# Two-layer graph transformer with edge attention over 200,000 edges

A Trainium2 kernel in raw Bass, and a series of changes to it. Each change is traced through the code, then its result is given.

Node features stay in `x_all` as 49 tiles of 128 rows, and each layer turns them into query and key/value tables in DRAM. A preamble normalises the tiles (`early`), counts node degrees with one-hot matmuls accumulated in `counts`, and adds the degree term before writing the first tables. Edges are then taken in 196 chunks of 1024: key/value rows are gathered, queries are spread by one-hot matmul, and exponentials of clipped scores weight messages that are summed into `acc` per 128-row window, with a window starting at every 64 rows. `node_tile` reads `acc` and finishes each layer; a general path replaces the chunk loop when the edge order is irregular. Every engine has a `Lane` queue with its own completion counter, each DMA adds 16 to a named counter, and `after` lists become semaphore waits placed ahead of the instruction.

## The inputs

The reference program's inputs, by name, type and shape:

~~~text
x: float32 [6250, 128]
src: int32 [200000]
dst: int32 [200000]
L0_gnn_Wq: float32 [2, 128, 128]
L0_gnn_bq: float32 [2, 128]
L0_gnn_Wk: float32 [2, 128, 128]
L0_gnn_bk: float32 [2, 128]
L0_gnn_Wv: float32 [2, 128, 128]
L0_gnn_bv: float32 [2, 128]
L0_gnn_Wo: float32 [2, 128, 128]
L0_gnn_bo: float32 [2, 128]
L0_gnn_Wpos: float32 [2, 128, 128]
L0_gnn_bpos: float32 [2, 128]
L0_gnn_Wdeg: float32 [2, 1, 128]
L0_gnn_bdeg: float32 [2, 128]
L0_gnn_ln1_g: float32 [2, 128]
L0_gnn_ln1_b: float32 [2, 128]
L0_gnn_ln2_g: float32 [2, 128]
L0_gnn_ln2_b: float32 [2, 128]
L0_gnn_W1: float32 [2, 128, 512]
L0_gnn_b1: float32 [2, 512]
L0_gnn_W2: float32 [2, 512, 128]
L0_gnn_b2: float32 [2, 128]
~~~

## The kernel

This version passes the check below. Parts that the changes do not touch are left out, as marked.

~~~python
from contextlib import ExitStack
import concourse.bass as bass
from concourse import mybir
ALU = mybir.AluOpType
ACT = mybir.ActivationFunctionType
AX_X = mybir.AxisListType.X
F32 = mybir.dt.float32
I32 = mybir.dt.int32
BF16 = mybir.dt.bfloat16
U8 = mybir.dt.uint8
P = 128
N, D, H, L, FF, E = 6250, 128, 8, 2, 512, 200000
HD = D // H
NT = -(-N // P)
NP = NT * P
LAST = N - (NT - 1) * P
T = 8
CH = T * P
NC = -(-E // CH)
EP = NC * CH
HALF = P // 2
NW = (N - 1) // HALF + 1
QROWS = (NW - 1) * HALF + P
MW = D + H
FC = FF // P
QKV = 3 * D
FAR = 1 << 14
OUTSIDE = 255
LIMIT = 50.0
EPS = 1e-5
RING_KV = 4
WORK = 5
LAG = 1
EARLY = 2
CPT = -(-P * E // (N * CH))
HG = 32
HEAD_START = 8
OUT_TILES = 6
NEWTON = 3
RSQRT_MAGIC = float(0x5F3759DF)
class Counter:
    def __init__(self, sem):
        self.sem, self.value = sem, 0
class Lane:
    def __init__(self, done):
        self.done, self.queue, self.seen = done, [], {}
        self.before, self.regular, self.general = self.queue, [], []
    def done_point(self):
        return self.done, self.done.value
    def wait(self, *points):
        for counter, value in points:
            if self.seen.get(counter, 0) < value:
                self.seen[counter] = value
                self.queue.append(lambda e, s=counter.sem, v=value: e.wait_ge(s, v))
    def do(self, instruction, *args, after=(), **kw):
        self.wait(*after)
        self.done.value += 1
        self.queue.append(lambda e: instruction(*args, **kw).then_inc(self.done.sem, 1))
        return self.done, self.done.value
    def part(self, last, instruction, *args, after=(), **kw):
        if last:
            return self.do(instruction, *args, after=after, **kw)
        self.wait(*after)
        self.queue.append(lambda e: instruction(*args, **kw))
    def dma(self, counter, start, *args, after=(), **kw):
        self.wait(*after)
        counter.value += 16
        self.queue.append(lambda e: start(*args, **kw).then_inc(counter.sem, 16))
        return counter, counter.value
    def play(self, engine, irregular):
        for step in self.before:
            step(engine)
        is_irregular = engine.value_load(irregular, min_val=0, max_val=2 * NC)
        with engine.If(is_irregular == 0):
            for step in self.regular:
                step(engine)
        with engine.Else():
            for step in self.general:
                step(engine)
class Ring:
    def __init__(self, buffers):
        self.buffers, self.free, self.turn = buffers, [()] * len(buffers), 0
    def take(self):
        i = self.turn % len(self.buffers)
        self.turn += 1
        free, self.free[i] = self.free[i], None
        assert free is not None, "the buffer is still held"
        return i, self.buffers[i], free
def graph_transformer(nc, x, src, dst, Wq, bq, Wk, bk, Wv, bv, Wo, bo, Wpos, bpos, Wdeg, bdeg,
                      ln1_g, ln1_b, ln2_g, ln2_b, W1, b1, W2, b2, out):
    with ExitStack() as ctx:
        def sb(name, shape, dt=F32):
            return ctx.enter_context(nc.sbuf_tensor(name, shape, dt))
        def counter(name):
            return Counter(ctx.enter_context(nc.semaphore(name)))
        kv_table = [nc.dram_tensor(f"kv_table{l}", [NP, 2 * D], F32).ap() for l in range(L)]
        q_table = [nc.dram_tensor(f"q_table{l}", [QROWS, D], F32).ap() for l in range(L)]
        rel_table = nc.dram_tensor("rel_table", [EP], U8).ap()
        win_table = nc.dram_tensor("win_table", [NW, 2], I32).ap()
# ... lines 100 to 144 left out
        def carve(size):
            nonlocal n_bufs
            n_bufs += size
            return scratch[:, n_bufs - size:n_bufs]
# ... lines 149 to 153 left out
        in_acc = NW * MW // QKV
        def qkv_early(lo, hi):
            mem, first = (accf, 0) if lo < in_acc else (scratch, in_acc)
            return mem[:, (lo - first) * QKV:(hi - first) * QKV].rearrange("p (j n) -> p j n", n=QKV)
# ... lines 158 to 167 left out
        src_hi = hist[:, 2 * n_lo + 3 * n_hi:2 * n_lo + 3 * n_hi + NC * T]
        src_digits = [hist[:, 2 * i * NC * T:2 * (i + 1) * NC * T].bitcast(I32) for i in range(2)]
        by_chunk = sb("by_chunk", [1, 8, NC])
        first_i, last_i, base_i = (by_chunk[:, i, :].bitcast(I32) for i in range(3))
        base = by_chunk[:, 3, :]
        one_row = by_chunk[:, 4:8, :]
        psum = ctx.enter_context(nc.psum_tensor("psum", [P, 8, 512], F32))
        q_edge_ring = Ring([psum[:, 2 * i:2 * i + 2, :].rearrange("p b n -> p (b n)") for i in range(2)])
        sum_ring = Ring([psum[:, 4, 0:MW]])
        node_ring = Ring([psum[:, 5 + i, :] for i in range(3)])
        early_ring = Ring([psum[:, i, :] for i in range(5)])
        sp, pe, act, dve, pool = (Lane(counter(n)) for n in ("sp_done", "pe_done", "act_done", "dve_done", "pool_done"))
        c_const = counter("weights_in")
        c_x = counter("x_in")
        c_src, c_src_any = counter("src_in"), counter("src_in_any_order")
        c_dst, c_bounds = counter("dst_in"), counter("bounds_in")
        c_rel_out = counter("rel_out")
        c_q_out, c_kv_out = ([counter(f"{n}_out{i}") for i in range(WORK)] for n in ("q", "kv"))
        c_tables = [counter(f"first_tables_out{i}") for i in range(4)]
        c_zero = counter("zero_rows_out")
        c_win = counter("win_table_out")
        g_in, g_rows = counter("general_in"), counter("general_gathered")
        g_dve, g_pe, g_act = (counter(f"general_{n}") for n in ("dve", "pe", "act"))
        c_kv = [counter(f"gathered{i}") for i in range(RING_KV)]
        c_rel = [counter(f"rel_in{i}") for i in range(2)]
        c_qwin = [counter(f"q_win_in{i}") for i in range(2)]
        c_self = [counter(f"self_in{i}") for i in range(WORK)]
        c_xin = [counter(f"x_again{i}") for i in range(WORK)]
        c_out = [counter(f"out{i}") for i in range(WORK)]
        x_full = x[0:(NT - 1) * P, :].rearrange("(j p) f -> p j f", p=P)
        pad_x = dve.do(nc.vector.memset, x_all[:, NT - 1, :], 0.0)
        src_any_in = sp.dma(c_src_any, nc.sync.dma_start, src_idx[:], src.rearrange("(p k) -> p k", p=P))
        sp.dma(c_x, nc.sync.dma_start, x_all[:, 0:NT - 1, :], x_full)
        x_in = sp.dma(c_x, nc.sync.dma_start, x_all[0:LAST, NT - 1, :], x[(NT - 1) * P:N, :], after=[pad_x])
        def const(to, what):
            sp.dma(c_const, nc.sync.dma_start, to, what, allow_slow_non_contiguous=True)
        for l in range(L):
            for i, (W, b) in enumerate(((Wq, bq), (Wk, bk), (Wv, bv))):
# ... lines 206 to 230 left out
        for t_, off in ((ident, 0), (down, -HALF), (up, HALF)):
            shapes_in = pool.do(nc.gpsimd.affine_select, out=t_[:], in_=ones[:], pattern=[[1, P]], compare_op=ALU.is_equal, fill=0.0, base=-off,
                channel_multiplier=-1, after=[a])
        part_p = dve.do(nc.vector.tensor_tensor, wz[:, 0:P], iota[:], ident[:], ALU.mult, after=[iota_in, shapes_in])
        part_in = dve.do(nc.vector.tensor_reduce, part[:], wz[:, 0:P], AX_X, ALU.add, after=[part_p])
        neg_part_in = dve.do(nc.vector.tensor_scalar, neg_part[:], part[:], -1.0, None, ALU.mult, after=[part_in])
        pool.do(nc.gpsimd.memset, small[:, 0:1], EPS)
        small_in = pool.do(nc.gpsimd.memset, small[:, 1:2], 1.5)
        zero_in = pool.do(nc.gpsimd.memset, zero_rows[:], 0.0)
        for l in range(L):
            zeros_out = act.dma(c_zero, nc.scalar.dma_start, q_table[l][NP:QROWS, :], zero_rows[:], after=[zero_in])
        a = pool.do(nc.gpsimd.iota, win_rows[:, :, 0], pattern=[[HALF, NW]], base=0, channel_multiplier=0)
        b = pool.do(nc.gpsimd.iota, win_rows[:, :, 1], pattern=[[1, NW]], base=0, channel_multiplier=0)
        win_out = act.dma(c_win, nc.scalar.dma_start, win_table.rearrange("(a w) b -> a w b", a=1), win_rows[:], after=[a, b])
        def ws(slot):
            w = work[:, slot, :]
            f = {"row": w[:, 0:P], "col": w[:, P:2 * P], "g": w[:, 2 * P:2 * P + 4 * P], "qkv": w[:, 5 * P:5 * P + QKV]}
            o = 5 * P + QKV
            return f, w[:, o:o + MW], w[:, o + MW:o + MW + 32]
        a = dve.do(nc.vector.tensor_scalar, src_digits[0], src_idx[:], HALF - 1, None, ALU.bitwise_and, after=[src_any_in])
        b = dve.do(nc.vector.tensor_scalar, src_digits[1], src_idx[:], HALF.bit_length() - 1, None, ALU.logical_shift_right, after=[src_any_in])
        a = dve.do(nc.vector.tensor_copy, src_lo, src_digits[0], after=[a])
        digits_in = dve.do(nc.vector.tensor_copy, src_hi, src_digits[1], after=[b])
        dst_i = src_idx[:].rearrange("p (c t) -> p c t", t=T)
        dst_in = act.dma(c_dst, nc.scalar.dma_start, dst_i, dst.rearrange("(c p t) -> p c t", p=P, t=T), after=[digits_in])
        counts = psum[0:HALF, 6, 0:NP // HALF]
        n_steps = NC * T // HG
        def histogram():
            for s in range(n_steps):
                _, lo, lo_free = lo_ring.take()
                i, hi, hi_free = hi_ring.take()
                g = slice(s * HG, (s + 1) * HG)
                a = dve.do(nc.vector.tensor_tensor, lo, src_lo[:, g].unsqueeze(1).to_broadcast([P, HALF, HG]), iota_rep[:, 0:HALF, :], ALU.is_equal,
                    after=[digits_in, rep_in, *lo_free])
                a = dve.do(nc.vector.tensor_tensor, hi, src_hi[:, g].unsqueeze(1).to_broadcast([P, NP // HALF, HG]), iota_rep, ALU.is_equal,
                    after=[*hi_free])
                for k in range(HG):
                    b = pe.part(k == HG - 1, nc.tensor.matmul, counts, lo[:, :, k], hi[:, :, k],
                                start=s == 0 and k == 0, stop=s == n_steps - 1 and k == HG - 1, after=[a])
                lo_ring.free[i] = hi_ring.free[i] = [b]
                yield b
        h_steps = histogram()
        for _ in range(HEAD_START):
            next(h_steps)
        s1 = dve.do(nc.vector.tensor_scalar, w_qkv[:, :, 0:D], w_qkv[:, :, 0:D], HD ** -0.5, None, ALU.mult, after=[weights_in])
        s2 = dve.do(nc.vector.tensor_scalar, b_qkv[:, :, 0:D], b_qkv[:, :, 0:D], HD ** -0.5, None, ALU.mult, after=[weights_in])
        weights_in = dve.do(nc.vector.tensor_tensor, cols[:, :, 6:7], cols[:, :, 0:1], cols[:, :, 1:2], ALU.add, after=[weights_in, s1, s2])
        a = dve.do(nc.vector.tensor_scalar, work[:, 0, 0:P], ones[:], cols[:, 0, 7:8], None, ALU.mult, after=[weights_in, shapes_in])
        wz_sum = pe.do(nc.tensor.matmul, psum[:, 7, 0:QKV], work[:, 0, 0:P], w_qkv[:, 0, :], start=True, stop=True, after=[a])
        def rsqrt(v, y, t, after):
            a = dve.do(nc.vector.tensor_scalar, t.bitcast(I32), v.bitcast(I32), 1, None, ALU.logical_shift_right, after=after)
            a = dve.do(nc.vector.tensor_scalar, y.bitcast(I32), t.bitcast(I32), -1.0, RSQRT_MAGIC, ALU.mult, ALU.add, after=[a])
            for _ in range(NEWTON):
                if v.shape[1] == 1:
                    a = dve.do(nc.vector.tensor_scalar, t, y, y, v, ALU.mult, ALU.mult, after=[a])
                else:
                    a = dve.do(nc.vector.tensor_tensor, t, y, y, ALU.mult, after=[a])
                    a = dve.do(nc.vector.tensor_tensor, t, t, v, ALU.mult, after=[a])
                a = dve.do(nc.vector.tensor_scalar, t, t, -0.5, 1.5, ALU.mult, ALU.add, after=[a])
                a = dve.do(nc.vector.tensor_tensor, y, y, t, ALU.mult, after=[a])
            return a
# ... lines 292 to 303 left out
        def chunk_windows():
            shift = HALF.bit_length() - 1
            a = dve.do(nc.vector.tensor_scalar, window[:], first_i, shift, None, ALU.logical_shift_right, after=[bounds_in])
            a = dve.do(nc.vector.tensor_scalar, base_i, window[:], shift, None, ALU.logical_shift_left, after=[a])
            a = dve.do(nc.vector.tensor_copy, base, base_i, after=[a])
            windows_in = a
            a = dve.do(nc.vector.tensor_tensor, passes[:], last_i, base_i, ALU.subtract, after=[a])
            a = dve.do(nc.vector.tensor_scalar, passes[:], passes[:], P.bit_length() - 1, None, ALU.logical_shift_right, after=[a])
            wide = one_row[:, 0, :]
            a = dve.do(nc.vector.tensor_copy, wide, passes[:], after=[a])
            b = dve.do(nc.vector.tensor_scalar, passes[:], wide, 1.0, None, ALU.add, after=[a])
            a = dve.do(nc.vector.tensor_scalar, one_row[:, 1, :], wide, 1.0, None, ALU.add, after=[a])
            c = dve.do(nc.vector.tensor_reduce, one_row[:, 2, 0:1], one_row[:, 1, :], AX_X, ALU.add, after=[a])
            steps_in = dve.do(nc.vector.tensor_copy, steps[:], one_row[:, 2, 0:1], after=[c])
            turns = range(CPT + LAG, NC, CPT)
            late_row = one_row[:, 3, 0:len(turns)]
            d = dve.do(nc.vector.tensor_scalar, late_row, iota[0:1, 0:len(turns)], float(P), float(P), ALU.mult, ALU.add, after=[iota_in])
            d = dve.do(nc.vector.tensor_tensor, late_row, first_i[:, CPT + LAG:NC:CPT], late_row, ALU.is_lt, after=[bounds_in, d])
            d = dve.do(nc.vector.tensor_reduce, one_row[:, 2, 1:2], late_row, AX_X, ALU.add, after=[d])
            d = dve.do(nc.vector.scalar_tensor_tensor, out=one_row[:, 2, 2:3], in0=one_row[:, 2, 0:1], scalar=-float(NC),
                       in1=one_row[:, 2, 1:2], op0=ALU.add, op1=ALU.add, after=[c, d])
            plan_in = dve.do(nc.vector.tensor_copy, irregular[:], one_row[:, 2, 2:3], after=[d])
            a = b
            i, ps, free = early_ring.take()
            a = pe.do(nc.tensor.matmul, ps[:, 0:NC], ones[0:1, :], base, start=True, stop=True, after=[a, shapes_in, *free])
            whole = src_idx[:].bitcast(F32)
            a = dve.do(nc.vector.tensor_tensor, whole.rearrange("p (c t) -> p c t", t=T), dst_i,
                       ps[:, 0:NC].unsqueeze(2).to_broadcast([P, NC, T]), ALU.subtract, after=[a, dst_in])
            early_ring.free[i] = [a]
            rel_in = dve.do(nc.vector.tensor_scalar, rel[:].rearrange("p c t -> p (c t)"), whole, float(OUTSIDE), None, ALU.min, after=[a])
            rel_out = act.dma(c_rel_out, nc.scalar.dma_start, rel_table.rearrange("(c p t) -> p c t", p=P, t=T), rel[:],
                allow_slow_non_contiguous=True, after=[rel_in])
            src_in = act.dma(c_src, nc.scalar.dma_start, src_idx[:].rearrange("p (c t) -> p c t", t=T),
                             src.rearrange("(c p t) -> p c t", p=P, t=T), after=[rel_in])
            return windows_in, steps_in, plan_in, rel_in, rel_out, src_in
        qkv_early_in = [None] * NT
        def transposed(xhat, ring, hT, after, g_col, b_col):
            i, ps, free = ring.take()
            a = pe.do(nc.tensor.transpose, ps[:, 0:P], xhat, ident[:], after=[*after, shapes_in, *free])
            yield
            a = act.do(nc.scalar.activation, hT, ps[:, 0:P], ACT.Identity, scale=g_col, bias=b_col, after=[a, weights_in])
            ring.free[i] = [a]
            yield a
        work_free = [[wz_in]] + [[] for _ in range(WORK - 1)]
        work_turn = [0]
        def take_work():
            s = work_turn[0] % WORK
            work_turn[0] += 1
            return s, work_free[s]
        def early(j):
            s, free = take_work()
            f, _, _ = ws(s)
            a = act.do(nc.scalar.activation, f["row"], x_all[:, j, :], ACT.Identity, scale=rstd0[:, j:j + 1], bias=shift0[:, j:j + 1],
                       after=[stats0, *free])
            yield
            for a in transposed(f["row"], early_ring, f["col"], [a], cols[:, 0, 2:3], cols[:, 0, 3:4]):
                yield
            i, ps, free = early_ring.take()
            pe.part(False, nc.tensor.matmul, ps[:, 0:P], w_pos[:, 0, :], f["col"], start=True, stop=False, after=[a, *free])
            a = pe.do(nc.tensor.matmul, ps[:, 0:P], ident[:], f["col"], start=False, stop=True)
            yield
            a = act.do(nc.scalar.activation, f["row"], ps[:, 0:P], ACT.Identity, bias=cols[:, 0, 6:7], after=[a])
            early_ring.free[i] = [a]
            yield
            i, ps, free = early_ring.take()
            a = pe.do(nc.tensor.matmul, ps[:, 0:QKV], f["row"], w_qkv[:, 0, :], start=True, stop=True, after=[a, *free])
            yield
            row = qkv_early(j, j + 1)[:, 0, :]
            a = act.do(nc.scalar.copy, row, ps[:, 0:QKV], after=[a])
            early_ring.free[i] = [a]
            work_free[s] = [a]
            qkv_early_in[j] = pool.do(nc.gpsimd.tensor_tensor, row, row, b_qkv[:, 0, :], ALU.add, after=[a])
        def pipeline(generators, width, between=None):
            waiting, active = list(generators), []
            while waiting or active:
                if waiting and len(active) < width:
                    active.append(waiting.pop(0))
                active = [g for g in active if next(g, True) is not True]
                if between is not None:
                    next(between, None)
        chunk_points = []
        def beside():
            for n, _ in enumerate(h_steps):
                if n == n_steps // 3:
                    chunk_points.extend(chunk_windows())
                yield
                yield
        pipeline([early(j) for j in range(NT)], WORK - 1, beside())
        windows_in, steps_in, plan_in, rel_in, rel_out, src_in = chunk_points
        for _ in h_steps:
            pass
        hist_done = (pe.done, pe.done.value)
        dw = [deg_w[:, i * NT:(i + 1) * NT] for i in range(5)]
        valid, deg, dev, sq, one = dw[0], dw[1], dw[2], dw[3], dw[4]
        a = pool.do(nc.gpsimd.affine_select, out=valid, in_=ones[:, 0:NT], pattern=[[-P, NT]], compare_op=ALU.is_ge,
                                              fill=0.0, base=N - 1, channel_multiplier=-1, after=[shapes_in, part_in])
        halves = stat[0:HALF, 12 * NT:14 * NT]
        b = dve.do(nc.vector.tensor_copy, halves, counts, after=[hist_done])
        halves = halves.rearrange("p (j h) -> p j h", h=2)
        pe.part(False, nc.tensor.matmul, psum[:, 7, 0:NT], ident[0:HALF, :], halves[:, :, 0], start=True, stop=False, after=[b])
        hist_done = pe.do(nc.tensor.matmul, psum[:, 7, 0:NT], up[0:HALF, :], halves[:, :, 1], start=False, stop=True)
        b = dve.do(nc.vector.scalar_tensor_tensor, out=deg, in0=psum[:, 7, 0:NT], scalar=1.0, in1=valid, op0=ALU.add, op1=ALU.mult, after=[a, hist_done, part_in])
        a = dve.do(nc.vector.tensor_reduce, one[:, 0:1], deg, AX_X, ALU.add, after=[b])
        total = psum[:, 7, 0:1]
        a = pe.do(nc.tensor.matmul, total, ones[:], one[:, 0:1], start=True, stop=True, after=[a])
# ... lines 409 to 417 left out
        a = dve.do(nc.vector.tensor_scalar, deg_z[:], dev, one[:, 7:8], None, ALU.mult, after=[a])
        a = pe.do(nc.tensor.transpose, psum[0:NT, 7, 0:P], deg_z[:], ident[:], after=[a])
        deg_in = dve.do(nc.vector.tensor_copy, deg_zT[:], psum[0:NT, 7, 0:P], after=[a])
        node_ring.free = [[deg_in]] * 3
        def qkv_tile(l, j, s, xpT, after, ring):
            f, _, _ = ws(s)
            i, ps, free = ring.take()
            a = pe.do(nc.tensor.matmul, ps[:, 0:QKV], xpT, w_qkv[:, l, :], start=True, stop=True, after=[*after, *free])
            yield
            a = dve.do(nc.vector.tensor_tensor, f["qkv"], ps[:, 0:QKV], b_qkv[:, l, :], ALU.add, after=[a])
            ring.free[i] = [a]
            rows_ = slice(j * P, (j + 1) * P)
            kv = sp.dma(c_kv_out[s], nc.sync.dma_start, kv_table[l][rows_, :], f["qkv"][:, D:QKV], after=[a])
            q = sp.dma(c_q_out[s], nc.sync.dma_start, q_table[l][rows_, :], f["qkv"][:, 0:D])
            work_free[s] = [q, kv]
            kv_out[l].append(kv)
            q_out[l].append(q)
        q_out, kv_out = [[], []], [[], []]
        starts = [*range(0, in_acc, OUT_TILES), *range(in_acc, NT, OUT_TILES)]
        queues = (sp, nc.sync.dma_start), (act, nc.scalar.dma_start)
        for to, cols_, points, slots in ((kv_table[0], slice(D, QKV), kv_out[0], c_tables[0:2]), (q_table[0], slice(0, D), q_out[0], c_tables[2:4])):
            for n, (lo, hi) in enumerate(zip(starts, [*starts[1:], NT])):
                for j in range(lo, hi):
                    row = qkv_early(j, j + 1)[:, 0, cols_]
                    last = dve.do(nc.vector.scalar_tensor_tensor, out=row, in0=wz[:, cols_], scalar=deg_z[:, j:j + 1], in1=row,
                                  op0=ALU.mult, op1=ALU.add, after=[deg_in, wz_in, qkv_early_in[j]])
                lane, start = queues[n % 2]
                points.append(lane.dma(slots[n % 2], start, to[lo * P:hi * P, :].rearrange("(j p) n -> p j n", p=P),
                                       qkv_early(lo, hi)[:, :, cols_], after=[last]))
            points[:] = points[-2:]
        before_edges = [*q_out[0], *kv_out[0], last, rel_out, hist_done, plan_in, act.done_point()]
        acc_zero = dve.do(nc.vector.memset, accf, 0.0, after=before_edges)
        lanes = (sp, pe, act, dve, pool)
        for lane in lanes:
            lane.wait(plan_in, steps_in)
        early_free = [p for r in early_ring.free for p in r]
        scratch_free = before_edges
        counters = [v for v in (*[lane.done for lane in lanes], *c_q_out, *c_kv_out, *c_kv, *c_rel, *c_qwin, *c_self, *c_xin, *c_out)]
        snapshot = ([v.value for v in counters], [dict(lane.seen) for lane in lanes], [list(w) for w in work_free],
                    [list(f) for f in node_ring.free], work_turn[0])
        kv_free, rel_free, qwin_free, att_free = [], [], [], []
        prod_free, ok_free, acc_cleared = [], [], []
        acc_in, state = {}, {}
        def begin(queues):
            values, seen, free, node_free, turn = snapshot
            for v, value in zip(counters, values):
                v.value = value
            for lane, s_, queue in zip(lanes, seen, queues):
                lane.seen, lane.queue = dict(s_), queue
            for b in range(WORK):
                work_free[b] = list(free[b])
            work_turn[0] = turn
            node_ring.free = [list(f) for f in node_free]
            for r in (q_edge_ring, sum_ring, onehot_ring, onehotT_ring, msg_ring):
                r.free, r.turn = [early_free + scratch_free] * len(r.buffers), 0
            kv_free[:] = [[hist_done]] * RING_KV
            rel_free[:], qwin_free[:], att_free[:] = [[], []], [[], []], [[], []]
            prod_free[:], ok_free[:], acc_cleared[:] = scratch_free, [], []
            acc_in["last"] = acc_zero
            del q_out[1][:], kv_out[1][:]
            state.clear()
        def load_rel(c):
            b = c % 2
            r = sp.dma(c_rel[b], nc.sync.dma_start, rel_b[:, b, :], rel_table[c * CH:(c + 1) * CH].partition_broadcast(P),
                       after=[rel_out, *rel_free[b]])
            state[c] = {"rel": r}
        def load_queries(l, c):
            b = c % 2
            def q_load():
                w = nc.sync.value_load(window[0:1, c:c + 1], min_val=0, max_val=NW - 1)
                return nc.sync.dma_start(q_win[:, b, :], q_table[l][bass.ds(w * HALF, P), :])
            state[c]["q"] = sp.dma(c_qwin[b], q_load, after=[windows_in, zeros_out, *q_out[l], *qwin_free[b]])
        def gather(l, c):
            k = c % RING_KV
            pool.wait(src_in, *kv_out[l], *kv_free[k])
            for t in range(T):
                g = pool.dma(c_kv[k], nc.gpsimd.indirect_dma_start, kv_ring[:, k, t, :], None, kv_table[l],
                    bass.IndirectOffsetOnAxis(ap=src_idx[:, c * T + t:c * T + t + 1], axis=0))
            state.setdefault(("g", c), g)
            state[("g", c)] = g
        def exp_and_ln():
            act.queue.append(lambda e: e.preload_act_table_set("natural_log_exp_and_others"))
        def onehot(c):
            i, s_, free = onehot_ring.take()
            a = dve.do(nc.vector.tensor_tensor, s_, rel[:, c, :].unsqueeze(2).to_broadcast([P, T, P]), iota[:].unsqueeze(1).to_broadcast([P, T, P]),
                ALU.is_equal, after=[rel_in, iota_in, *free])
            state[c].update(S=s_, S_i=i, S_in=a)
        def onehotT(c):
            st = state[c]
            i, sT, free = onehotT_ring.take()
            a = act.do(nc.scalar.activation, sT, rel_b[:, c % 2, :], ACT.Abs, bias=neg_part[:], after=[st["rel"], neg_part_in, *free])
            rel_free[c % 2] = [a]
            a = act.do(nc.scalar.activation, sT, sT, ACT.Relu, bias=1.0, scale=-1.0, after=[a])
            st.update(ST=sT.rearrange("p (m t) -> p m t", t=T), ST_i=i, ST_in=a)
        def spread(c):
            st = state[c]
            i, ps, free = q_edge_ring.take()
            pe.wait(st["ST_in"], st["q"], *free)
            for t in range(T):
                a = pe.part(t == T - 1, nc.tensor.matmul, ps[:, t * P:(t + 1) * P], st["ST"][:, :, t], q_win[:, c % 2, :],
                            start=True, stop=True)
            onehotT_ring.free[st["ST_i"]] = [a]
            qwin_free[c % 2] = [a]
            st.update(qe=ps, qe_i=i, qe_in=a)
        def products(c):
            st = state[c]
            k = c % RING_KV
            a = dve.do(nc.vector.tensor_tensor, prod.rearrange("p (t d) -> p t d", t=T), st["qe"].rearrange("p (t d) -> p t d", t=T),
                                                 kv_ring[:, k, :, 0:D], ALU.mult,
                       after=[st["qe_in"], state[("g", c)], *prod_free])
            q_edge_ring.free[st["qe_i"]] = [a]
            st.update(prod_in=a)
        def scores(c):
            st = state[c]
            b = c % 2
            a = dve.do(nc.vector.tensor_reduce, att[:, b, :, :].rearrange("p t h -> p (t h)"),
                                                 prod.rearrange("p (g d) -> p g d", d=HD), AX_X, ALU.add,
                       after=[st["prod_in"], *att_free[b]])
            prod_free[:] = [a]
            d = dve.do(nc.vector.tensor_tensor, att_ok[:], att[:, b], att[:, b], ALU.is_equal, after=[a, *ok_free])
            a = dve.do(nc.vector.tensor_scalar, att_clip[:], att[:, b], -LIMIT, LIMIT, ALU.max, ALU.min, after=[a, *ok_free])
            a = dve.do(nc.vector.tensor_tensor, att[:, b], att_clip[:], att_ok[:], ALU.mult, after=[a, d])
            ok_free[:] = [a]
            st.update(att_in=a)
        def weights_of(c):
            st = state[c]
            b = c % 2
            mi, m_, free = msg_ring.take()
            a = act.do(nc.scalar.activation, m_[:, :, D:MW], att[:, b], ACT.Exp, after=[st["att_in"], *free])
            att_free[b] = [a]
            st.update(m=m_, m_i=mi, ex_in=a)
# ... lines 549 to 563 left out
        def accumulate(c):
            st = state.pop(c)
            def add():
                w = nc.vector.value_load(window[0:1, c:c + 1], min_val=0, max_val=NW - 1)
                row = acc[:, bass.ds(w, 1), :].rearrange("p a m -> p (a m)")
                return nc.vector.tensor_tensor(row, row, st["sum"], ALU.add)
            a = dve.do(add, after=[st["sum_in"], acc_in["last"], *acc_cleared])
            acc_in["last"] = a
            acc_in["chunks"] = c + 1
            sum_ring.free[st["sum_i"]] = [a]
        def statistics(j, tiny, after):
            a = dve.do(nc.vector.bn_stats, tiny[:, 0:6], x_all[:, j, :], after=after)
            return dve.do(nc.vector.bn_aggr, tiny[:, 6:8], tiny[:, 0:6], after=[a])
        def normalised(j, tiny, to, a):
            mean, v, y, t = (tiny[:, i:i + 1] for i in (6, 8, 9, 10))
            a = act.do(nc.scalar.activation, v, tiny[:, 7:8], ACT.Identity, bias=small[:, 0:1], after=[a, small_in])
# ... lines 580 to 588 left out
        def node_tile(l, j):
# ... lines 590 to 618 left out
            if 2 * j + 1 < NW:
                parts.append((up, acc[:, 2 * j + 1, :]))
            pe.wait(a, acc_in["last"], *free)
            pe.part(False, nc.tensor.matmul, ps[:, 0:MW], ident[:], own, start=True, stop=False)
            for n, (m_, what) in enumerate(parts):
# ... lines 624 to 670 left out
            for n in range(FC):
                a = pe.part(n == FC - 1, nc.tensor.matmul, ps[:, 0:D], f["g"][:, n * P:(n + 1) * P], w_2[:, l, n, :],
                            start=False, stop=n == FC - 1)
            yield
            a = dve.do(nc.vector.tensor_tensor, x_all[:, j, :], x_all[:, j, :], ps[:, 0:D], ALU.add, after=[a])
            node_ring.free[i] = [a]
            if l + 1 < L:
                b = statistics(j, tiny, [a])
                for a in normalised(j, tiny, f["row"], b):
                    yield
                for a in transposed(f["row"], node_ring, f["col"], [a], cols[:, l + 1, 2:3], cols[:, l + 1, 3:4]):
                    yield
                b = act.do(nc.scalar.activation, f["g"][0:NT, 0:D], w_deg[:], ACT.Copy, scale=ident[0:NT, j:j + 1], after=[a])
                yield
                i, ps, free = node_ring.take()
                pe.part(False, nc.tensor.matmul, ps[:, 0:P], w_pos[:, l + 1, :], f["col"], start=True, stop=False, after=[a, *free])
                pe.part(False, nc.tensor.matmul, ps[:, 0:P], ident[:], f["col"], start=False, stop=False)
                a = pe.do(nc.tensor.matmul, ps[:, 0:P], f["g"][0:NT, 0:D], deg_zT[:], start=False, stop=True, after=[b])
                yield
                a = act.do(nc.scalar.activation, f["row"], ps[:, 0:P], ACT.Identity, bias=cols[:, l + 1, 6:7], after=[a])
                node_ring.free[i] = [a]
                yield
                yield from qkv_tile(l + 1, j, s, f["row"], [a], node_ring)
            else:
                n = n_real
                a = dve.do(nc.vector.tensor_tensor, x_all[0:n, j, :], x_all[0:n, j, :], f["qkv"][0:n, D:2 * D], ALU.add, after=[a, x_in_again])
                b = statistics(j, tiny, [a])
                for a in normalised(j, tiny, f["col"], b):
                    yield
                a = sp.dma(c_out[s], nc.sync.dma_start, out[j * P:j * P + n, :], f["col"][0:n, :], after=[a])
                work_free[s] = [a]
        def outputs_written():
            sp.wait(*[(c, c.value) for c in (*c_out, *c_q_out, *c_kv_out)], rel_out, zeros_out, win_out)
        DVE_OPS = 11
        def general_edges(l):
# ... lines 706 to 710 left out
            N_IN = 5
            def load_steps(e):
                n = general_n[e]
                window_number = e.alloc_register(f"window_number{l}")
                with e.Fori(0, NC) as c:
# ... lines 716 to 719 left out
                    with e.Fori(0, count):
# ... lines 721 to 723 left out
                        for to, what in ((any_idx[:], src[edges].rearrange("(p t) -> p t", p=P)),
# ... lines 725 to 727 left out
                                         (q0, q_table[l][bass.ds(w * HALF, P), :])):
                            e.dma_start(to, what).then_inc(g_in.sem, 16)
                        e.reg_add(window_number, window_number, 2)
                        e.reg_add(n, n, 1)
            def over_steps(e, body):
                n = general_n[e]
                total = e.value_load(steps[0:1, 0:1], min_val=NC, max_val=NC + NW)
                with e.Fori(0, total):
                    body(e, e.snap(n))
            def gather_step(e, n):
                e.wait_ge(g_in.sem, n * (16 * N_IN) + 16 * N_IN)
                e.reg_add(general_n[e], general_n[e], 1)
                for t in range(T):
                    e.indirect_dma_start(rows_in[:, t, :], None, kv_table[l],
                                         bass.IndirectOffsetOnAxis(ap=any_idx[:, t:t + 1], axis=0)).then_inc(g_rows.sem, 16)
            def product_step(e, n):
                e.wait_ge(g_dve.sem, n * DVE_OPS + 5)
                e.wait_ge(g_in.sem, n * (16 * N_IN) + 16 * N_IN)
                ST = any_ST.rearrange("p (m t) -> p m t", t=T)
                for t in range(T):
                    last = e.matmul(any_q[:, t * P:(t + 1) * P], ST[:, :, t], q0, start=True, stop=True)
                last.then_inc(g_pe.sem, 1)
                e.wait_ge(g_dve.sem, n * DVE_OPS + 11)
                for t in range(T):
                    last = e.matmul(any_sum, any_S[:, t, :], any_msg[:, t, :], start=t == 0, stop=t == T - 1)
                last.then_inc(g_pe.sem, 1)
                e.reg_add(general_n[e], general_n[e], 1)
            def exp_step(e, n):
                e.wait_ge(g_dve.sem, n * DVE_OPS + 10)
                e.activation(any_msg[:, :, D:MW], score, ACT.Exp).then_inc(g_act.sem, 1)
                e.reg_add(general_n[e], general_n[e], 1)
            def vector_step(e, n):
                done = [1]
                def op(instruction, *args):
                    instruction(*args).then_inc(g_dve.sem, 1)
                    done[0] += 1
                    e.wait_ge(g_dve.sem, n * DVE_OPS + done[0])
# ... lines 765 to 772 left out
                op(e.tensor_tensor, prod.rearrange("p (t d) -> p t d", t=T), any_q.rearrange("p (t d) -> p t d", t=T),
                   rows_in[:, :, 0:D], ALU.mult)
                op(e.tensor_reduce, score.rearrange("p t h -> p (t h)"), prod.rearrange("p (g d) -> p g d", d=HD), AX_X, ALU.add)
                op(e.tensor_tensor, att_ok[:], score, score, ALU.is_equal)
                op(e.tensor_scalar, score, score, -LIMIT, LIMIT, ALU.max, ALU.min)
                op(e.tensor_tensor, score, score, att_ok[:], ALU.mult)
                e.wait_ge(g_act.sem, n + 1)
                op(e.tensor_tensor, any_msg[:, :, 0:D].rearrange("p t (h d) -> p t h d", d=HD),
                   rows_in[:, :, D:2 * D].rearrange("p t (h d) -> p t h d", d=HD),
                   any_msg[:, :, D:MW].unsqueeze(3).to_broadcast([P, T, H, HD]), ALU.mult)
                e.wait_ge(g_pe.sem, n * 2 + 2)
                e.reg_add(general_n[e], general_n[e], 1)
                w = e.value_load(any_win[0:1, 1:2], min_val=0, max_val=NW - 1)
                row = acc[:, bass.ds(w, 1), :].rearrange("p a m -> p (a m)")
                op(e.tensor_tensor, row, row, any_sum, ALU.add)
            start = [windows_in, steps_in, win_out, zeros_out, acc_zero, *q_out[l], *kv_out[l], *acc_cleared, *early_free,
                     *[lane.done_point() for lane in (pe, act, dve)]]
            for lane, body in ((sp, load_steps), (pool, gather_step), (pe, product_step), (act, exp_step), (dve, vector_step)):
                lane.wait(*start)
                if l == 0:
                    lane.queue.append(general_begin)
                if lane is sp:
                    lane.queue.append(load_steps)
                else:
                    lane.queue.append(lambda e, body=body: over_steps(e, body))
            acc_in["last"] = dve.do(nc.vector.memset, any_base[:], 0.0)
            acc_in["chunks"] = NC
        general_n = {}
        def general_begin(e):
            general_n[e] = e.alloc_register("general_step")
            e.reg_mov(general_n[e], 0)
        begin([lane.general for lane in lanes])
        dve.queue.append(lambda e: e.memset(any_base[:], 0.0).then_inc(g_dve.sem, 1))
        for l in range(L):
            exp_and_ln()
            general_edges(l)
            pipeline([node_tile(l, j) for j in range(NT)], WORK - 1)
        outputs_written()
        begin([lane.regular for lane in lanes])
        for l in range(L):
            active, waiting = [], [node_tile(l, j) for j in range(NT)]
            acc_in["chunks"] = 0
            def advance():
                active[:] = [g for g in active if next(g, True) is not True]
            exp_and_ln()
            for c in range(RING_KV):
                gather(l, c)
            for c in range(2):
                load_rel(c)
                load_queries(l, c)
            for c in range(2):
                onehotT(c)
                load_rel(c + 2)
            spread(0)
            load_queries(l, 2)
            onehot(0)
            for c in range(NC):
                if c + 1 < NC:
                    spread(c + 1)
                products(c)
                scores(c)
                weights_of(c)
                if c + 2 < NC:
                    onehotT(c + 2)
                if c + 3 < NC:
                    load_queries(l, c + 3)
# ... lines 839 to 848 left out
                if c == NC - 1:
                    accumulate(c)
                elif waiting and len(active) < WORK - 1 and c + EARLY >= CPT * (NT - len(waiting) + 1) + LAG:
                    active.append(waiting.pop(0))
                advance()
            while active or waiting:
                if waiting and len(active) < WORK - 1:
                    active.append(waiting.pop(0))
                advance()
            state.clear()
# ... lines 859 to 865 left out
_PARAMS = ["Wq", "bq", "Wk", "bk", "Wv", "bv", "Wo", "bo", "Wpos", "bpos", "Wdeg", "bdeg",
           "ln1_g", "ln1_b", "ln2_g", "ln2_b", "W1", "b1", "W2", "b2"]
def kernel(**inputs):
# ... lines 869 to 877 left out
    args = [nc.dram_tensor(f"in_{k}", a.shape, mybir.dt.from_np(a.dtype), kind="ExternalInput").ap()
            for k, a in arrays.items()]
    args.append(nc.dram_tensor("out_0", (N, D), F32, kind="ExternalOutput").ap())
# ... lines 881 to 884 left out
~~~

## The check

Each version is built for the chip and then run in the instruction-level simulator with its race detector on. The run must end, and the outputs must be finite and agree with the reference within bounds. A version can fail by a data race (a PSUM bank conflict among them), a semaphore race, a deadlock, NaN or inf, wrong values, a read of memory that it has not written, or a refusal by the build. The simulator fills memory that was never written with NaN and refuses most reads of bytes that still belong to an earlier tile.

## Change 1, to the kernel above

~~~diff
--- before.py
+++ after.py
@@ -247,8 +247,8 @@
             f = {"row": w[:, 0:P], "col": w[:, P:2 * P], "g": w[:, 2 * P:2 * P + 4 * P], "qkv": w[:, 5 * P:5 * P + QKV]}
             o = 5 * P + QKV
             return f, w[:, o:o + MW], w[:, o + MW:o + MW + 32]
-        a = dve.do(nc.vector.tensor_scalar, src_digits[0], src_idx[:], HALF - 1, None, ALU.bitwise_and, after=[src_any_in])
-        b = dve.do(nc.vector.tensor_scalar, src_digits[1], src_idx[:], HALF.bit_length() - 1, None, ALU.logical_shift_right, after=[src_any_in])
+        a = dve.do(nc.vector.tensor_scalar, src_digits[0], src_idx[:], P - 1, None, ALU.bitwise_and, after=[src_any_in])
+        b = dve.do(nc.vector.tensor_scalar, src_digits[1], src_idx[:], P.bit_length() - 1, None, ALU.logical_shift_right, after=[src_any_in])
         a = dve.do(nc.vector.tensor_copy, src_lo, src_digits[0], after=[a])
         digits_in = dve.do(nc.vector.tensor_copy, src_hi, src_digits[1], after=[b])
         dst_i = src_idx[:].rearrange("p (c t) -> p c t", t=T)
@@ -274,7 +274,9 @@
             next(h_steps)
         s1 = dve.do(nc.vector.tensor_scalar, w_qkv[:, :, 0:D], w_qkv[:, :, 0:D], HD ** -0.5, None, ALU.mult, after=[weights_in])
         s2 = dve.do(nc.vector.tensor_scalar, b_qkv[:, :, 0:D], b_qkv[:, :, 0:D], HD ** -0.5, None, ALU.mult, after=[weights_in])
-        weights_in = dve.do(nc.vector.tensor_tensor, cols[:, :, 6:7], cols[:, :, 0:1], cols[:, :, 1:2], ALU.add, after=[weights_in, s1, s2])
+        s3 = dve.do(nc.vector.tensor_tensor, w_pos[:], w_pos[:], ident[:].unsqueeze(1).to_broadcast([P, L, P]), ALU.add,
+                    after=[weights_in, shapes_in])
+        weights_in = dve.do(nc.vector.tensor_tensor, cols[:, :, 6:7], cols[:, :, 0:1], cols[:, :, 1:2], ALU.add, after=[weights_in, s1, s2, s3])
         a = dve.do(nc.vector.tensor_scalar, work[:, 0, 0:P], ones[:], cols[:, 0, 7:8], None, ALU.mult, after=[weights_in, shapes_in])
         wz_sum = pe.do(nc.tensor.matmul, psum[:, 7, 0:QKV], work[:, 0, 0:P], w_qkv[:, 0, :], start=True, stop=True, after=[a])
         def rsqrt(v, y, t, after):
@@ -359,8 +361,7 @@
             for a in transposed(f["row"], early_ring, f["col"], [a], cols[:, 0, 2:3], cols[:, 0, 3:4]):
                 yield
             i, ps, free = early_ring.take()
-            pe.part(False, nc.tensor.matmul, ps[:, 0:P], w_pos[:, 0, :], f["col"], start=True, stop=False, after=[a, *free])
-            a = pe.do(nc.tensor.matmul, ps[:, 0:P], ident[:], f["col"], start=False, stop=True)
+            a = pe.do(nc.tensor.matmul, ps[:, 0:P], w_pos[:, 0, :], f["col"], start=True, stop=True, after=[a, *free])
             yield
             a = act.do(nc.scalar.activation, f["row"], ps[:, 0:P], ACT.Identity, bias=cols[:, 0, 6:7], after=[a])
             early_ring.free[i] = [a]
@@ -386,8 +387,8 @@
             for n, _ in enumerate(h_steps):
                 if n == n_steps // 3:
                     chunk_points.extend(chunk_windows())
-                yield
-                yield
+                for _ in range(2 + n % 2):
+                    yield
         pipeline([early(j) for j in range(NT)], WORK - 1, beside())
         windows_in, steps_in, plan_in, rel_in, rel_out, src_in = chunk_points
         for _ in h_steps:
@@ -684,7 +685,6 @@
                 yield
                 i, ps, free = node_ring.take()
                 pe.part(False, nc.tensor.matmul, ps[:, 0:P], w_pos[:, l + 1, :], f["col"], start=True, stop=False, after=[a, *free])
-                pe.part(False, nc.tensor.matmul, ps[:, 0:P], ident[:], f["col"], start=False, stop=False)
                 a = pe.do(nc.tensor.matmul, ps[:, 0:P], f["g"][0:NT, 0:D], deg_zT[:], start=False, stop=True, after=[b])
                 yield
                 a = act.do(nc.scalar.activation, f["row"], ps[:, 0:P], ACT.Identity, bias=cols[:, l + 1, 6:7], after=[a])
~~~

The change splits source indices at P instead of HALF, folds `ident` into `w_pos` in place of the identity matmuls, and slows the histogram's pace beside `early`. Two things are to be checked: whether the digits in `src_lo` and `src_hi` match the one-hot ranges, `counts` and `halves` that consume them, and whether every matmul reading `w_pos` follows `s3` and needs the identity exactly once.

The two `tensor_scalar` lines mask with P - 1 = 127 and shift by P.bit_length() - 1 = 7, so `src_lo` runs over 0..127 and `src_hi` over 0..48. Their readers split at 64: `lo` compares with `iota_rep[:, 0:HALF, :]`, 64 candidates, and `counts` is `psum[0:HALF, 6, 0:NP // HALF]`, 98 columns. `halves.rearrange("p (j h) -> p j h", h=2)` gives column 2j to rows 0–63 of tile j and, through `up`, column 2j + 1 to its rows 64–127.

Source 64 becomes (64, 0): no candidate equals 64, its one-hot is zero, and the edge is not counted. Source 128 becomes (0, 1), and column 1 is credited to node 64. The digits and their readers disagree, so `deg` is wrong.

`s3` waits for `weights_in` and `shapes_in`, the new `weights_in` waits for `s3`, and `transposed` waits for that before the `w_pos` matmuls. Each adds the identity once, since (W + I).T @ col is the old sum. That place holds, but the wrong degree feature `deg_z` scales `wz` in every first-table row, so the outputs are wrong.

Verdict: it gives wrong values.

Result: the version gave wrong values.

~~~text
output 0 (6250, 128): relative error 7.489e-01 (under 2e-2 is asked for); farthest at (213, 74): -2.737347364425659 for 1.6668965816497803
~~~

## Change 2, to the kernel above

~~~diff
--- before.py
+++ after.py
@@ -274,7 +274,9 @@
             next(h_steps)
         s1 = dve.do(nc.vector.tensor_scalar, w_qkv[:, :, 0:D], w_qkv[:, :, 0:D], HD ** -0.5, None, ALU.mult, after=[weights_in])
         s2 = dve.do(nc.vector.tensor_scalar, b_qkv[:, :, 0:D], b_qkv[:, :, 0:D], HD ** -0.5, None, ALU.mult, after=[weights_in])
-        weights_in = dve.do(nc.vector.tensor_tensor, cols[:, :, 6:7], cols[:, :, 0:1], cols[:, :, 1:2], ALU.add, after=[weights_in, s1, s2])
+        s3 = dve.do(nc.vector.tensor_tensor, w_pos[:], w_pos[:], ident[:].unsqueeze(1).to_broadcast([P, L, P]), ALU.add,
+                    after=[weights_in, shapes_in])
+        weights_in = dve.do(nc.vector.tensor_tensor, cols[:, :, 6:7], cols[:, :, 0:1], cols[:, :, 1:2], ALU.add, after=[weights_in, s1, s2, s3])
         a = dve.do(nc.vector.tensor_scalar, work[:, 0, 0:P], ones[:], cols[:, 0, 7:8], None, ALU.mult, after=[weights_in, shapes_in])
         wz_sum = pe.do(nc.tensor.matmul, psum[:, 7, 0:QKV], work[:, 0, 0:P], w_qkv[:, 0, :], start=True, stop=True, after=[a])
         def rsqrt(v, y, t, after):
@@ -359,8 +361,7 @@
             for a in transposed(f["row"], early_ring, f["col"], [a], cols[:, 0, 2:3], cols[:, 0, 3:4]):
                 yield
             i, ps, free = early_ring.take()
-            pe.part(False, nc.tensor.matmul, ps[:, 0:P], w_pos[:, 0, :], f["col"], start=True, stop=False, after=[a, *free])
-            a = pe.do(nc.tensor.matmul, ps[:, 0:P], ident[:], f["col"], start=False, stop=True)
+            a = pe.do(nc.tensor.matmul, ps[:, 0:P], w_pos[:, 0, :], f["col"], start=True, stop=True, after=[a, *free])
             yield
             a = act.do(nc.scalar.activation, f["row"], ps[:, 0:P], ACT.Identity, bias=cols[:, 0, 6:7], after=[a])
             early_ring.free[i] = [a]
@@ -386,8 +387,8 @@
             for n, _ in enumerate(h_steps):
                 if n == n_steps // 3:
                     chunk_points.extend(chunk_windows())
-                yield
-                yield
+                for _ in range(2 + n % 2):
+                    yield
         pipeline([early(j) for j in range(NT)], WORK - 1, beside())
         windows_in, steps_in, plan_in, rel_in, rel_out, src_in = chunk_points
         for _ in h_steps:
@@ -684,7 +685,6 @@
                 yield
                 i, ps, free = node_ring.take()
                 pe.part(False, nc.tensor.matmul, ps[:, 0:P], w_pos[:, l + 1, :], f["col"], start=True, stop=False, after=[a, *free])
-                pe.part(False, nc.tensor.matmul, ps[:, 0:P], ident[:], f["col"], start=False, stop=False)
                 a = pe.do(nc.tensor.matmul, ps[:, 0:P], f["g"][0:NT, 0:D], deg_zT[:], start=False, stop=True, after=[b])
                 yield
                 a = act.do(nc.scalar.activation, f["row"], ps[:, 0:P], ACT.Identity, bias=cols[:, l + 1, 6:7], after=[a])
~~~

The change adds `ident` into `w_pos` once, drops the separate identity matmuls in both layers, and alternates two and three yields per histogram step in `beside`. Two things are to be checked: whether every matmul reading `w_pos` is ordered after `s3` and needs the identity exactly once, and whether `chunk_points` is filled, with a free `early_ring` buffer, before it is unpacked.

`s3` is a DVE add into both layers of `w_pos`, after `weights_in` and `shapes_in`; the rebound `weights_in` lists `s3`. In `early` and in `node_tile` the `f["col"]` operand comes from the activation in `transposed`, which waits for `weights_in`, and the `w_pos` matmul waits for that activation. The matmul computes lhsT.T @ rhs, and (W + I).T @ col equals the two products it replaces; both printed `ident` matmuls on `f["col"]` are gone. Order and count hold.

After `HEAD_START`, 49 - 8 = 41 histogram steps remain. Each `early` generator lasts seven `next` calls and four run at once, so 49 tiles need 91 iterations. Step 2k starts at call 5k + 1, so n = 16 falls at call 41 and fills `chunk_points`. Generators take an `early_ring` buffer on calls 2, 4 and 6 and free it on the next call, at most two takes per iteration; the buffer taken five takes earlier is already free. Calls end at step 36, and `for _ in h_steps` issues the last four before `hist_done`.

Verdict: it passes the check.

Result: the version passed the check.

## Change 3, to the kernel above

~~~diff
--- before.py
+++ after.py
@@ -183,7 +183,7 @@
         c_dst, c_bounds = counter("dst_in"), counter("bounds_in")
         c_rel_out = counter("rel_out")
         c_q_out, c_kv_out = ([counter(f"{n}_out{i}") for i in range(WORK)] for n in ("q", "kv"))
-        c_tables = [counter(f"first_tables_out{i}") for i in range(4)]
+        c_tables = [counter(f"first_tables_out{i}") for i in range(8)]
         c_zero = counter("zero_rows_out")
         c_win = counter("win_table_out")
         g_in, g_rows = counter("general_in"), counter("general_gathered")
@@ -433,25 +433,28 @@
             kv_out[l].append(kv)
             q_out[l].append(q)
         q_out, kv_out = [[], []], [[], []]
-        starts = [*range(0, in_acc, OUT_TILES), *range(in_acc, NT, OUT_TILES)]
+        in_scratch = [(lo, min(lo + OUT_TILES, NT)) for lo in range(in_acc, NT, OUT_TILES)]
+        in_sums = [(lo, min(lo + OUT_TILES, in_acc)) for lo in range(0, in_acc, OUT_TILES)]
         queues = (sp, nc.sync.dma_start), (act, nc.scalar.dma_start)
-        for to, cols_, points, slots in ((kv_table[0], slice(D, QKV), kv_out[0], c_tables[0:2]), (q_table[0], slice(0, D), q_out[0], c_tables[2:4])):
-            for n, (lo, hi) in enumerate(zip(starts, [*starts[1:], NT])):
-                for j in range(lo, hi):
-                    row = qkv_early(j, j + 1)[:, 0, cols_]
-                    last = dve.do(nc.vector.scalar_tensor_tensor, out=row, in0=wz[:, cols_], scalar=deg_z[:, j:j + 1], in1=row,
-                                  op0=ALU.mult, op1=ALU.add, after=[deg_in, wz_in, qkv_early_in[j]])
-                lane, start = queues[n % 2]
-                points.append(lane.dma(slots[n % 2], start, to[lo * P:hi * P, :].rearrange("(j p) n -> p j n", p=P),
-                                       qkv_early(lo, hi)[:, :, cols_], after=[last]))
-            points[:] = points[-2:]
+        scratch_out = []
+        for to, cols_, points, slots in ((kv_table[0], slice(D, QKV), kv_out[0], c_tables[0:4]), (q_table[0], slice(0, D), q_out[0], c_tables[4:8])):
+            for groups, out_points, slots in ((in_scratch, scratch_out, slots[0:2]), (in_sums, points, slots[2:4])):
+                for n, (lo, hi) in enumerate(groups):
+                    for j in range(lo, hi):
+                        row = qkv_early(j, j + 1)[:, 0, cols_]
+                        last = dve.do(nc.vector.scalar_tensor_tensor, out=row, in0=wz[:, cols_], scalar=deg_z[:, j:j + 1], in1=row,
+                                      op0=ALU.mult, op1=ALU.add, after=[deg_in, wz_in, qkv_early_in[j]])
+                    lane, start = queues[n % 2]
+                    out_points.append(lane.dma(slots[n % 2], start, to[lo * P:hi * P, :].rearrange("(j p) n -> p j n", p=P),
+                                               qkv_early(lo, hi)[:, :, cols_], after=[last]))
+                out_points[:] = [(c, c.value) for c in c_tables if c.value and c in [point[0] for point in out_points]]
+            points += scratch_out[-2:]
         before_edges = [*q_out[0], *kv_out[0], last, rel_out, hist_done, plan_in, act.done_point()]
-        acc_zero = dve.do(nc.vector.memset, accf, 0.0, after=before_edges)
         lanes = (sp, pe, act, dve, pool)
         for lane in lanes:
             lane.wait(plan_in, steps_in)
         early_free = [p for r in early_ring.free for p in r]
-        scratch_free = before_edges
+        scratch_free = [*scratch_out, last, rel_out, hist_done, plan_in, act.done_point()]
         counters = [v for v in (*[lane.done for lane in lanes], *c_q_out, *c_kv_out, *c_kv, *c_rel, *c_qwin, *c_self, *c_xin, *c_out)]
         snapshot = ([v.value for v in counters], [dict(lane.seen) for lane in lanes], [list(w) for w in work_free],
                     [list(f) for f in node_ring.free], work_turn[0])
@@ -473,9 +476,11 @@
             kv_free[:] = [[hist_done]] * RING_KV
             rel_free[:], qwin_free[:], att_free[:] = [[], []], [[], []], [[], []]
             prod_free[:], ok_free[:], acc_cleared[:] = scratch_free, [], []
-            acc_in["last"] = acc_zero
             del q_out[1][:], kv_out[1][:]
             state.clear()
+        def clear_acc():
+            acc_cleared[:] = [act.do(nc.scalar.memzero, acc[:, NW // 2:, :], after=before_edges)]
+            acc_in["last"] = dve.do(nc.vector.memset, acc[:, 0:NW // 2, :], 0.0, after=before_edges)
         def load_rel(c):
             b = c % 2
             r = sp.dma(c_rel[b], nc.sync.dma_start, rel_b[:, b, :], rel_table[c * CH:(c + 1) * CH].partition_broadcast(P),
@@ -785,7 +790,7 @@
                 w = e.value_load(any_win[0:1, 1:2], min_val=0, max_val=NW - 1)
                 row = acc[:, bass.ds(w, 1), :].rearrange("p a m -> p (a m)")
                 op(e.tensor_tensor, row, row, any_sum, ALU.add)
-            start = [windows_in, steps_in, win_out, zeros_out, acc_zero, *q_out[l], *kv_out[l], *acc_cleared, *early_free,
+            start = [windows_in, steps_in, win_out, zeros_out, acc_in["last"], *q_out[l], *kv_out[l], *acc_cleared, *early_free,
                      *[lane.done_point() for lane in (pe, act, dve)]]
             for lane, body in ((sp, load_steps), (pool, gather_step), (pe, product_step), (act, exp_step), (dve, vector_step)):
                 lane.wait(*start)
@@ -805,6 +810,8 @@
         dve.queue.append(lambda e: e.memset(any_base[:], 0.0).then_inc(g_dve.sem, 1))
         for l in range(L):
             exp_and_ln()
+            if l == 0:
+                clear_acc()
             general_edges(l)
             pipeline([node_tile(l, j) for j in range(NT)], WORK - 1)
         outputs_written()
@@ -826,6 +833,8 @@
             spread(0)
             load_queries(l, 2)
             onehot(0)
+            if l == 0:
+                clear_acc()
             for c in range(NC):
                 if c + 1 < NC:
                     spread(c + 1)
~~~

The change writes the first tables from scratch before those from `accf`, on eight `c_tables` counters, and moves the clearing of `acc` into `clear_acc`, split between two engines. Two things are to be checked: whether `scratch_free` covers every DMA still reading scratch before its buffers are reused, and whether both halves of `acc` are cleared after their last reader and before any accumulation on either path.

in_acc is 34, so `in_scratch` has three groups and `in_sums` six. Per table, the scratch groups use two counters and reach 32 and 16; the `accf` groups use two others and reach 48 and 48. `out_points[:]` is rebuilt from `c.value` after a group list is finished, and no later DMA touches those counters. `scratch_out` ends with four points at final totals, 32, 16, 32 and 16, which only complete transfers can meet. `scratch_free` adds `last`, `rel_out`, `hist_done`, `plan_in` and `act.done_point()`, so every scratch-reading table DMA is covered. `kv_out[0]` and `q_out[0]` each hold four final totals, so table readers see all rows.

`before_edges` lists both, hence every DMA that reads `accf`. `clear_acc` waits for it on two engines: ACT zeroes windows 49 to 97, DVE windows 0 to 48. On the regular path it precedes the chunk loop, and `accumulate` waits for `acc_in["last"]` and `*acc_cleared`. On the general path it precedes `general_edges(0)`, whose `start` carries both points to all five lanes. Both halves are zero before any addition.

Verdict: it passes the check.

Result: the version passed the check.

## Change 4, on top of change 2

~~~diff
--- before.py
+++ after.py
@@ -387,8 +387,8 @@
             for n, _ in enumerate(h_steps):
                 if n == n_steps // 3:
                     chunk_points.extend(chunk_windows())
-                for _ in range(2 + n % 2):
-                    yield
+                yield
+                yield
         pipeline([early(j) for j in range(NT)], WORK - 1, beside())
         windows_in, steps_in, plan_in, rel_in, rel_out, src_in = chunk_points
         for _ in h_steps:
~~~

The change returns `beside` to two yields per histogram step, keeping the folded `w_pos`. Two things are to be checked: whether `chunk_windows` always finds its `early_ring` buffer free and fills `chunk_points` before they are unpacked, and whether `hist_done` still follows the last histogram matmul into `counts`, wherever the pipeline stops advancing `h_steps`.

`HEAD_START` uses 8 of 49 histogram steps, leaving 41. An `early` generator lasts seven `next` calls, four run at once, and 49 tiles take 91 iterations, each with one call to `beside`. With two yields, step n starts at call 2n + 1, so n = n_steps // 3 = 16 arrives at call 33 and extends `chunk_points`. Generators take an `early_ring` buffer on calls 2, 4 and 6 and set `early_ring.free[i]` on the following call, with at most two takes per iteration. The buffer `chunk_windows` gets was last taken five takes earlier, at least two iterations back, so it is free; `chunk_windows` also frees it before returning. The unpacking finds all six points.

The last step, n = 40, is issued at call 81, before the pipeline ends, so `for _ in h_steps` has nothing left. `hist_done` is then `pe.done.value`, at or above the increment on that step's k = 31 matmul. The TensorEngine page of the Trainium skill states that matmuls complete in program order, so the wait before copying `counts` into `halves` covers all 1568.

Verdict: it passes the check.

Result: the version passed the check.
